# Spreading the interleaved shared-MLP and routing work on the tensor engine over more attention steps, with a retuned step table

A Trainium2 kernel in raw Bass, reviewed for correctness before it was run.

## The reference

~~~python
import numpy as np
import jax
import jax.numpy as jnp
def _softmax(x, axis=-1):
    return jax.nn.softmax(x, axis=axis)
def _gelu(x):
    return jax.nn.gelu(x, approximate=True)
def _silu(x):
    return jax.nn.silu(x)
def _sigmoid(x):
    return jax.nn.sigmoid(x)
def _layernorm(x, axis=-1, eps=1e-05):
    m = jnp.mean(x, axis=axis, keepdims=True)
    v = jnp.var(x, axis=axis, keepdims=True)
    return (x - m) / jnp.sqrt(v + eps)
def _scatter_add(tgt, idx, src, axis=0):
    return tgt.at[idx].add(src)
def _segment_sum(src, seg, n):
    return jax.ops.segment_sum(src, seg, n)
kernel_name = 'mk_hybrid_d1_jaxref_r8_8d0e67'
def setup_inputs(seed: int=0):
    np.random.seed(seed)
    _w = jnp.asarray
    def _L0_attn_a_setup():
        import math
        import jax, jax.numpy as jnp
        import numpy as np
        B, T, C = (2, 256, 256)
        H, G = (16, 4)
        D = C // H
        KV = G * D
        SOFT_CAP = 50.0
        EPS = 1e-06
        def _rmsnorm(x, w):
            rms = jnp.linalg.norm(x, axis=-1, keepdims=True) / math.sqrt(x.shape[-1])
            return w * (x / (rms + EPS))
        def _rotary_tables(seq_len, dim):
            inv_freq = 1.0 / 10000.0 ** (jnp.arange(0, dim, 2, dtype=jnp.float32) / dim)
            t = jnp.arange(seq_len, dtype=jnp.float32)
            freqs = jnp.outer(t, inv_freq)
            return (jnp.cos(freqs), jnp.sin(freqs))
        def _apply_rope(x, cos, sin):
            d = x.shape[-1] // 2
            x1, x2 = (x[..., :d], x[..., d:])
            c = cos[None, :, None, :]
            s = sin[None, :, None, :]
            return jnp.concatenate([x1 * c + x2 * s, -x1 * s + x2 * c], axis=-1)
        key = jax.random.key(seed)
        ks = jax.random.split(key, 5)
        s = 1.0 / math.sqrt(C)
        return {'x': jax.random.normal(ks[0], (B, T, C), jnp.float32), 'Wq': jax.random.normal(ks[1], (C, C), jnp.float32) * s, 'Wk': jax.random.normal(ks[2], (KV, C), jnp.float32) * s, 'Wv': jax.random.normal(ks[3], (KV, C), jnp.float32) * s, 'Wo': jax.random.normal(ks[4], (C, C), jnp.float32) * s, 'bo': jnp.zeros((C,), jnp.float32), 'q_norm_w': jnp.ones((D,), jnp.float32), 'k_norm_w': jnp.ones((D,), jnp.float32)}
    _L0_attn_a_in = _L0_attn_a_setup()
    def _L0_attn_b_setup():
        import jax, jax.numpy as jnp
        import numpy as np
        C = 8.0
        B, S, D = (4, 512, 256)
        key = jax.random.key(seed)
        k1, k2, k3, k4 = jax.random.split(key, 4)
        x = jax.random.normal(k1, (B, S, D), dtype=jnp.float32)
        std = 1.0 / np.sqrt(D)
        Wa = jax.random.normal(k2, (D, D), dtype=jnp.float32) * std
        Wx = jax.random.normal(k3, (D, D), dtype=jnp.float32) * std
        ba = jnp.zeros((D,), dtype=jnp.float32)
        bx = jnp.zeros((D,), dtype=jnp.float32)
        u = jax.random.uniform(k4, (D,), minval=0.9, maxval=0.999, dtype=jnp.float32)
        Lam = -jnp.log(u ** (-1.0 / C) - 1.0)
        return {'x': x, 'Wa': Wa, 'Wx': Wx, 'ba': ba, 'bx': bx, 'Lam': Lam}
    _L0_attn_b_in = _L0_attn_b_setup()
    def _L0_ffn_setup():
        import jax, jax.numpy as jnp
        import numpy as np
        TOP_K = 6
        N_GROUP = 8
        TOPK_GROUP = 3
        CAPACITY = 96
        RSF = 1.0
        key = jax.random.key(seed)
        ks = jax.random.split(key, 8)
        B, S, H = (1, 512, 256)
        E, M = (64, 176)
        MS = 352
        sc = 0.02
        return {'hidden_states': jax.random.normal(ks[0], (B, S, H), jnp.float32), 'gate_weight': jax.random.normal(ks[1], (E, H), jnp.float32) * sc, 'Wg': jax.random.normal(ks[2], (E, M, H), jnp.float32) * sc, 'Wu': jax.random.normal(ks[3], (E, M, H), jnp.float32) * sc, 'Wd': jax.random.normal(ks[4], (E, H, M), jnp.float32) * sc, 'Sg': jax.random.normal(ks[5], (MS, H), jnp.float32) * sc, 'Su': jax.random.normal(ks[6], (MS, H), jnp.float32) * sc, 'Sd': jax.random.normal(ks[7], (H, MS), jnp.float32) * sc}
    _L0_ffn_in = _L0_ffn_setup()
    _d = {'L0_attn_a_x': _L0_attn_a_in['x'], 'L0_attn_a_Wq': _L0_attn_a_in['Wq'], 'L0_attn_a_Wk': _L0_attn_a_in['Wk'], 'L0_attn_a_Wv': _L0_attn_a_in['Wv'], 'L0_attn_a_Wo': _L0_attn_a_in['Wo'], 'L0_attn_a_bo': _L0_attn_a_in['bo'], 'L0_attn_a_q_norm_w': _L0_attn_a_in['q_norm_w'], 'L0_attn_a_k_norm_w': _L0_attn_a_in['k_norm_w'], 'L0_attn_b_Wa': _L0_attn_b_in['Wa'], 'L0_attn_b_Wx': _L0_attn_b_in['Wx'], 'L0_attn_b_ba': _L0_attn_b_in['ba'], 'L0_attn_b_bx': _L0_attn_b_in['bx'], 'L0_attn_b_Lam': _L0_attn_b_in['Lam'], 'L0_ffn_gate_weight': _L0_ffn_in['gate_weight'], 'L0_ffn_Wg': _L0_ffn_in['Wg'], 'L0_ffn_Wu': _L0_ffn_in['Wu'], 'L0_ffn_Wd': _L0_ffn_in['Wd'], 'L0_ffn_Sg': _L0_ffn_in['Sg'], 'L0_ffn_Su': _L0_ffn_in['Su'], 'L0_ffn_Sd': _L0_ffn_in['Sd']}
    _x0 = _d['L0_attn_a_x']
    _d['L0_attn_a_x'] = jax.random.normal(jax.random.fold_in(jax.random.key(seed), 1), (1, 2048, 256), dtype=_x0.dtype)
    del _x0
    return _d
def reference(L0_attn_a_x, L0_attn_a_Wq, L0_attn_a_Wk, L0_attn_a_Wv, L0_attn_a_Wo, L0_attn_a_bo, L0_attn_a_q_norm_w, L0_attn_a_k_norm_w, L0_attn_b_Wa, L0_attn_b_Wx, L0_attn_b_ba, L0_attn_b_bx, L0_attn_b_Lam, L0_ffn_gate_weight, L0_ffn_Wg, L0_ffn_Wu, L0_ffn_Wd, L0_ffn_Sg, L0_ffn_Su, L0_ffn_Sd):
    def _L0_attn_a_ref(x, Wq, Wk, Wv, Wo, bo, q_norm_w, k_norm_w):
        import math
        import jax, jax.numpy as jnp
        import numpy as np
        B, T, C = (2, 256, 256)
        H, G = (16, 4)
        D = C // H
        KV = G * D
        SOFT_CAP = 50.0
        EPS = 1e-06
        def _rmsnorm(x, w):
            rms = jnp.linalg.norm(x, axis=-1, keepdims=True) / math.sqrt(x.shape[-1])
            return w * (x / (rms + EPS))
        def _rotary_tables(seq_len, dim):
            inv_freq = 1.0 / 10000.0 ** (jnp.arange(0, dim, 2, dtype=jnp.float32) / dim)
            t = jnp.arange(seq_len, dtype=jnp.float32)
            freqs = jnp.outer(t, inv_freq)
            return (jnp.cos(freqs), jnp.sin(freqs))
        def _apply_rope(x, cos, sin):
            d = x.shape[-1] // 2
            x1, x2 = (x[..., :d], x[..., d:])
            c = cos[None, :, None, :]
            s = sin[None, :, None, :]
            return jnp.concatenate([x1 * c + x2 * s, -x1 * s + x2 * c], axis=-1)
        b, t, c = x.shape
        q = (x @ Wq.T).reshape(b, t, H, D)
        k = (x @ Wk.T).reshape(b, t, G, D)
        v = (x @ Wv.T).reshape(b, t, G, D)
        cos, sin = _rotary_tables(t, D)
        q = _apply_rope(_rmsnorm(q, q_norm_w), cos, sin)
        k = _apply_rope(_rmsnorm(k, k_norm_w), cos, sin)
        q = q.transpose(0, 2, 1, 3)
        k = jnp.repeat(k.transpose(0, 2, 1, 3), H // G, axis=1)
        v = jnp.repeat(v.transpose(0, 2, 1, 3), H // G, axis=1)
        att = jnp.einsum('bhqd,bhkd->bhqk', q, k) / math.sqrt(D)
        causal = jnp.tril(jnp.ones((t, t), bool))
        att = jnp.where(causal[None, None], att, -jnp.inf)
        att = SOFT_CAP * jnp.tanh(att / SOFT_CAP)
        att = jax.nn.softmax(att, axis=-1)
        y = jnp.einsum('bhqk,bhkd->bhqd', att, v)
        y = y.transpose(0, 2, 1, 3).reshape(b, t, c)
        return y @ Wo.T + bo
    def _L0_attn_b_ref(x, Wa, Wx, ba, bx, Lam):
        import jax, jax.numpy as jnp
        import numpy as np
        C = 8.0
        B, S, D = (4, 512, 256)
        r = jax.nn.sigmoid(jnp.einsum('bsd,hd->bsh', x, Wa) + ba)
        i = jax.nn.sigmoid(jnp.einsum('bsd,hd->bsh', x, Wx) + bx)
        log_a = -C * jax.nn.softplus(-Lam) * r
        a = jnp.exp(log_a)
        u = jnp.sqrt(1.0 - a ** 2) * (i * x)
        a_t = jnp.moveaxis(a, 1, 0)
        u_t = jnp.moveaxis(u, 1, 0)
        def step(h, au):
            at, ut = au
            h = at * h + ut
            return (h, h)
        h0 = jnp.zeros((x.shape[0], x.shape[2]), dtype=x.dtype)
        _, y = jax.lax.scan(step, h0, (a_t, u_t))
        return jnp.moveaxis(y, 0, 1)
    def _L0_ffn_ref(hidden_states, gate_weight, Wg, Wu, Wd, Sg, Su, Sd):
        import jax, jax.numpy as jnp
        import numpy as np
        TOP_K = 6
        N_GROUP = 8
        TOPK_GROUP = 3
        CAPACITY = 96
        RSF = 1.0
        B, S, H = hidden_states.shape
        E, M, _ = Wg.shape
        K, NG, TG, C = (TOP_K, N_GROUP, TOPK_GROUP, CAPACITY)
        x = hidden_states.reshape(-1, H)
        T = x.shape[0]
        logits = x.astype(jnp.float32) @ gate_weight.astype(jnp.float32).T
        scores = jax.nn.softmax(logits, axis=-1)
        group_scores = scores.reshape(T, NG, E // NG).max(axis=-1)
        _, gidx = jax.lax.top_k(group_scores, TG)
        gmask = jnp.zeros((T, NG), scores.dtype).at[jnp.arange(T)[:, None], gidx].set(1.0)
        smask = jnp.repeat(gmask, E // NG, axis=1)
        tmp_scores = jnp.where(smask > 0, scores, 0.0)
        topk_w, topk_i = jax.lax.top_k(tmp_scores, K)
        topk_w = topk_w * RSF
        flat = topk_i.reshape(-1)
        oh = jax.nn.one_hot(flat, E, dtype=jnp.int32)
        pos = jnp.sum(jnp.cumsum(oh, axis=0) * oh, axis=-1) - 1
        slot = flat * C + jnp.minimum(pos, C - 1)
        tok = jnp.arange(T * K) // K
        buf = jnp.zeros((E * C, H), x.dtype).at[slot].set(x[tok]).reshape(E, C, H)
        g = jnp.einsum('ech,emh->ecm', buf, Wg)
        u = jnp.einsum('ech,emh->ecm', buf, Wu)
        out = jnp.einsum('ecm,ehm->ech', jax.nn.silu(g) * u, Wd).reshape(E * C, H)
        yk = out[slot].reshape(T, K, H)
        y = jnp.sum(yk * topk_w[..., None].astype(yk.dtype), axis=1)
        shared = jax.nn.silu(x @ Sg.T) * (x @ Su.T) @ Sd.T
        return (y + shared).reshape(B, S, H)
    x = L0_attn_a_x
    x = x + _L0_attn_a_ref(_layernorm(x, axis=-1), L0_attn_a_Wq, L0_attn_a_Wk, L0_attn_a_Wv, L0_attn_a_Wo, L0_attn_a_bo, L0_attn_a_q_norm_w, L0_attn_a_k_norm_w)
    x = x + _L0_ffn_ref(_layernorm(x, axis=-1), L0_ffn_gate_weight, L0_ffn_Wg, L0_ffn_Wu, L0_ffn_Wd, L0_ffn_Sg, L0_ffn_Su, L0_ffn_Sd)
    x = x + _L0_attn_b_ref(_layernorm(x, axis=-1), L0_attn_b_Wa, L0_attn_b_Wx, L0_attn_b_ba, L0_attn_b_bx, L0_attn_b_Lam)
    x = x + _L0_ffn_ref(_layernorm(x, axis=-1), L0_ffn_gate_weight, L0_ffn_Wg, L0_ffn_Wu, L0_ffn_Wd, L0_ffn_Sg, L0_ffn_Su, L0_ffn_Sd)
    return x
_drawn_inputs = setup_inputs
def setup_inputs(seed=0):
    import zlib
    import numpy as np
    out = dict(_drawn_inputs(seed))
    spreads = {'L0_attn_a_bo': (0.0, 0.1),
     'L0_attn_a_q_norm_w': (1.0, 0.558),
     'L0_attn_a_k_norm_w': (1.0, 0.6),
     'L0_attn_b_ba': (0.0, 0.641),
     'L0_attn_b_bx': (0.0, 0.395)}
    factors = {'L0_ffn_gate_weight': 8.0, 'L0_ffn_Wg': 8.0, 'L0_ffn_Wu': 8.0, 'L0_ffn_Wd': 8.0}
    for name, (base, spread) in spreads.items():
        noise = np.random.default_rng([zlib.crc32(name.encode()), seed]).standard_normal(out[name].shape)
        drawn = base * np.exp(spread * noise) if base else spread * noise
        out[name] = jnp.asarray(drawn.astype(out[name].dtype))
    for name, factor in factors.items():
        out[name] = (out[name] * factor).astype(out[name].dtype)
    return out
~~~

## The kernel before

This version passed the check below.

Parts that the change does not touch are left out, as marked.

~~~python
from contextlib import ExitStack
import numpy as np
import concourse.bass as bass
from concourse import mybir
F32 = mybir.dt.float32
BF16 = mybir.dt.bfloat16
U32 = mybir.dt.uint32
I32 = mybir.dt.int32
ALU = mybir.AluOpType
ACT = mybir.ActivationFunctionType
AX = mybir.AxisListType
P = 128
T, C = 2048, 256
NT = T // P
CT = 4
NC = NT // CT
CW = CT * P
CH = C // P
H, G, D = 16, 4, 16
HG = H // G
QK = H + G
NPART = 6
SOFT_CAP = 50.0
E, M, CAP, TOPK, NGRP, TOPG = 64, 176, 96, 6, 8, 3
MH = M // 2
MS = 352
SMS = [(0, 128), (128, 256), (256, MS)]
SC = len(SMS)
EU = 8
EH = 4
NH = E // EH
RW = C + E + 4
VCOL = C + E
NACC = 4
YROWS = NACC * T + E
NXP = 2
K0 = NC - 1
QR = 24
BIG, YBIG = 8192.0, 16384.0
GATES = (0, 2, 1, 3)
ZW = 688
VW = 32
LN_EPS, RMS_EPS = 1e-5, 1e-6
# ... lines 44 to 70 left out
def hybrid_kernel(nc, x_d, wqkv_d, wo_d, bo_d, nw_d, gate_d, wgu_d, wd_d, sgu_d, sd_d, wab_d, bab_d,
                  const_d, cs_d, out_d, where):
    with ExitStack() as whole:
        def sem(name):
            return whole.enter_context(nc.semaphore(name))
        def keep(name, shape, dt=F32):
            return whole.enter_context(nc.sbuf_tensor(name, shape, dt))
        buf_d = [nc.dram_tensor(f"expert_in{f}", [E * CAP, RW], F32).ap() for f in range(2)]
        y_d = [nc.dram_tensor(f"expert_out{f}", [YROWS, C], F32).ap() for f in range(2)]
        buf_e = [b.rearrange("(e s) c -> s e c", s=CAP) for b in buf_d]
        xn_d = nc.dram_tensor("normed", [T, C], F32).ap()
        PS = whole.enter_context(nc.psum_tensor("PS", [P, 8, 512], F32))
        X = keep("X", [P, NT, C])
# ... lines 84 to 92 left out
        sgu = keep("sgu", [P, CH, 2 * MS])
        sd = keep("sd", [P, SC, C])
        WovT = keep("WovT", [E, T])
        tri = keep("tri", [P, P], BF16)
        onesb = keep("onesb", [P, P], BF16)
        xp = [keep(f"xp{i}", [P, CT, RW]) for i in range(NXP)]
        didx = [keep(f"didx{i}", [P, CT, TOPK], U32) for i in range(NXP)]
        red = keep("red", [P, CT])
        rsum = keep("rsum", [P, CT])
# ... lines 102 to 113 left out
        sth = keep("sth", [P, 2, CW])
        sact = keep("sact", [P, SC, CW])
        shared_space = keep("shared_space", [P, NT * QK * D])
        qk = shared_space[:].rearrange("p (t h d) -> p t h d", t=NT, h=QK)
# ... lines 118 to 121 left out
        sta = shared_space[:, 7 * CT * E:7 * CT * E + CW]
        def const(name):
            return consts[:, where[name][0]:where[name][1]]
        x_loaded = [sem(f"x_loaded{c}") for c in range(NC)]
# ... lines 126 to 130 left out
        bab_loaded, wab_loaded = map(sem, ("bab_loaded", "wab_loaded"))
        tails_psum, tails_ready, parts_ready, spare_psum, spare_taken = map(
            sem, ("tails_psum", "tails_ready", "parts_ready", "spare_psum", "spare_taken"))
        scores_ready, tanh_done, exp_done, probs_used, av_copied = map(
            sem, ("scores_ready", "tanh_done", "exp_done", "probs_used", "av_copied"))
# ... lines 136 to 140 left out
        shared_psum, shared_tanh, shared_act, shared_out, shared_added = map(
            sem, ("shared_psum", "shared_tanh", "shared_act", "shared_out", "shared_added"))
        dispatched = [sem(f"dispatched{i}") for i in range(NXP)]
        stored = [sem(f"stored{i}") for i in range(NXP)]
        last_index, last_rows, last_stored = map(sem, ("last_index", "last_rows", "last_stored"))
        w_ld = [sem(f"expert_weights{i}") for i in range(EU)]
# ... lines 147 to 221 left out
        def slot_values(dve, k):
            b, c = k % NXP, k % NC
            dve.scalar_tensor_tensor(nov, slot, CAP - 1.5, selb[:], ALU.is_lt, ALU.mult)
            dve.tensor_tensor(val, bcast(const("base"), 1, [P, CT, E]), slot, ALU.subtract)
            dve.drain()
            dve.tensor_tensor(val, val, nov, ALU.mult)
            dve.tensor_tensor(xp[b][:, :, C:C + E], wsel, nov, ALU.mult)
            dve.tensor_copy(xp[b][:, :, VCOL], const("ycode")[:, CT * c:CT * (c + 1)])
        def overflow(dve):
            dve.tensor_tensor(tw[:, :, E:2 * E], selb[:], nov, ALU.subtract)
# ... lines 232 to 235 left out
        def destination_rows(dve, k):
            return dve.tensor_scalar(didx[k % NXP][:], v8[:, :, 0:TOPK], -1.0, BIG, ALU.mult, ALU.add)
        def overflow_weights(dve, k):
            b, c = k % NXP, k % NC
            dve.tensor_tensor(tw[:, :, E:2 * E], tw[:, :, E:2 * E], bcast(const("tok")[:, CT * c:CT * (c + 1)], 2, [P, CT, E]), ALU.mult)
            return dve.tensor_tensor(tw[:, :, 0:E], wsel, xp[b][:, :, C:C + E], ALU.subtract)
        def dispatch_rows(pool, k):
            f, b = k // NC, k % NXP
            pool.wait_ge(rows_ready, k + 1)
            pool.wait_ge(routed, k + 1)
            for r in range(CT):
                for j in range(TOPK):
                    pool.indirect_dma_start(
                        out=buf_d[f], out_offset=bass.IndirectOffsetOnAxis(ap=didx[b][:, r, j:j + 1], axis=0),
                        in_=xp[b][:, r, :], in_offset=None, bounds_check=E * CAP - 1, oob_is_err=False)\
                        .then_inc(dispatched[b], 16)
        def store_normed(sp, k):
            sp.wait_ge(rows_ready, k + 1)
            sp.dma_start(xn_d.rearrange("(i p) c -> p i c", p=P)[:, (k % NC) * CT:(k % NC + 1) * CT, :],
                         xp[k % NXP][:, :, 0:C]).then_inc(stored[k % NXP], 16)
        with ExitStack() as ctx:
            def sb(name, shape, dt=F32):
                return ctx.enter_context(nc.sbuf_tensor(name, shape, dt))
# ... lines 259 to 272 left out
            rb = sb("rb", [P, CT, QK, D])
            ms = sb("ms", [P, CT * QK])
            ri = sb("ri", [P, CT * QK])
            rt = sb("rt", [P, CT * QK])
            QT = sb("QT", [NPART * D, QR, CW], BF16)
            KT = sb("KT", [NPART * D, G, T], BF16)
            V = sb("V", [P, G, NT, VW])
            tails = sb("tails", [P, G, NT])
            PR = sb("PR", [P, 3, HG, CW])
            av = sb("av", [P, 2, CW])
            rd = sb("rd", [P, CT, HG])
            ya = sb("ya", [P, CT, C])
            xna = [sact[:, 0:2, :].rearrange("p m (q n) -> p (m q) n", q=2), sth[:].rearrange("p m (q n) -> p (m q) n", q=2)]
            xnaT = [xnT, av]
            vrep = ya[:, 0:2, :].rearrange("p a (g j d) -> p (a g) j d", g=2, j=HG)
            yT = av
            zero = sb("zero", [P, ZW])
            S0, AV0, BG0 = 0, 4, 6
            block = ctx.enter_context(nc.Block())
            def first_step(c, g):
                return G * sum(CT * (i + 1) for i in range(c)) + g * CT * (c + 1)
            def cols(c, s):
                return max(0, s - CT * c) * P
            routed_in = (2, 3, 3)
            route_at = (dict(rows=11, logits=13, shared=(18, 34, 41), place=24, over=43, down=45),
                        dict(rows=11, logits=13, shared=(15, 22, 24), place=19, over=26, down=28),
                        dict(rows=34, logits=38, shared=(40, 47, 49), place=45, over=53, down=55))
            turned_values = ((6, 10, 14), (10, 18, 26), (16, 29, 39), (20, 36, 51))
            turned_heads = (31, 31, 32, 32, 33, 36, 36, 37, 37, 38)
            gate_piece, logits_piece = {}, {}
            @block.sync
            def _(sp):
                xt = x_d.rearrange("(i p) c -> p i c", p=P)
                sp.dma_start(X[:, 0:CT, :], xt[:, 0:CT, :]).then_inc(x_loaded[0], 16)
                sp.dma_start(consts[:], const_d).then_inc(c_loaded, 16)
                sp.dma_start(wqkv[:], wqkv_d).then_inc(w_loaded, 16)
                for c in range(1, NC):
                    sp.dma_start(X[:, CT * c:CT * (c + 1), :], xt[:, CT * c:CT * (c + 1), :]).then_inc(x_loaded[c], 16)
                sp.dma_start(cs[:], cs_d).then_inc(r_loaded, 16)
                sp.dma_start(nw[:], nw_d).then_inc(r_loaded, 16)
                sp.dma_start(bo[:], bo_d).then_inc(bo_loaded, 16)
                sp.dma_start(wo[:], wo_d).then_inc(wo_loaded, 16)
                for dst, src in ((wgate, gate_d), (sgu, sgu_d), (sd, sd_d)):
                    sp.dma_start(dst[:], src).then_inc(weights2_loaded, 16)
                sp.wait_ge(zero_ready, 1)
                sp.wait_ge(x_loaded[NC - 1], 16)
                for f in range(2):
                    for table, width in ((buf_d[f], 2 * RW), (y_d[f], ZW)):
                        flat = table.rearrange("r c -> (r c)").rearrange("(p n z) -> p n z", p=P, z=width)
                        sp.dma_start(flat, zero[:, 0:width].unsqueeze(1).to_broadcast([P, flat.shape[1], width])).then_inc(cleared, 16)
                for k in range(K0):
# ... lines 324 to 340 left out
            def _(pe):
                pe.wait_ge(c_loaded, 16)
                for c in range(NC):
                    pe.wait_ge(xna_ready, c + 1)
                    if c >= 2:
                        pe.wait_ge(xnaT_ready, c - 1)
                    for h in range(CH):
                        for r in range(CT):
                            last = pe.transpose(PS[:, 2 * (c % 2) + h, r * P:(r + 1) * P], xna[c % 2][:, r, h * P:(h + 1) * P], const("ident"))
                    last.then_inc(xnaT_psum, 1)
                    pe.wait_ge(xnaT_ready, c + 1)
                    if c == 0:
                        pe.wait_ge(w_loaded, 16)
                    for r in range(CT):
                        if c:
                            pe.wait_ge(qkv_copied, CT * (c - 1) + r + 1)
                        for h in range(CH):
                            last = pe.matmul(PS[:, 4 + r, 0:(H + 2 * G) * D], xnaT[c % 2][:, h, r * P:(r + 1) * P], wqkv[:, h, :],
                                             start=(h == 0), stop=(h == CH - 1))
                        last.then_inc(qkv_psum, 1)
                pe.wait_ge(qkv_copied, NT)
                for j in range(NT):
                    last = pe.matmul(PS[:, 0, 0:G * VW], consts[:, where["wide"][0] + P - j:where["wide"][0] + 2 * P - j],
                                     V[:, :, j, :], start=(j == 0), stop=(j == NT - 1))
                last.then_inc(sums_psum, 1)
                pieces = 0
                heads_piece, divided_piece, output_piece, rows_piece = {}, {}, {}, {}
                def spare_bank():
                    nonlocal pieces
                    if pieces >= 2:
                        pe.wait_ge(spare_taken, pieces - 1)
                    pieces += 1
                    return BG0 + (pieces - 1) % 2
                def turn_heads(c, a):
                    if a == 0:
                        pe.wait_ge(parts_ready, c + 1)
                    bank = PS[:, spare_bank(), :].bitcast(BF16)
                    for hh in range(2):
                        for r in range(CT):
                            last = pe.transpose(bank[0:NPART * D, hh * CW + r * P:hh * CW + (r + 1) * P],
                                                parts[:, r, 2 * a + hh, :, :].rearrange("p s d -> p (s d)"), identb[:])
                    last.then_inc(spare_psum, 1)
                    heads_piece[c] = pieces
                def turn_values(c, g):
                    bank = spare_bank()
                    pe.wait_ge(av_copied, c * G + g + 1)
                    for r in range(CT):
                        last = pe.transpose(PS[:, bank, r * P:(r + 1) * P], av[:, g % 2, r * P:(r + 1) * P], const("ident"))
                    last.then_inc(spare_psum, 1)
                    divided_piece[c] = pieces
                def turn_heads_out(c, h):
                    bank = spare_bank()
                    pe.wait_ge(spare_taken, divided_piece[c])
                    for r in range(CT):
                        last = pe.transpose(PS[:, bank, r * P:(r + 1) * P], ya[:, r, h * P:(h + 1) * P], const("ident"))
                    last.then_inc(spare_psum, 1)
                    output_piece[c] = pieces
                def project(c, r):
                    bank = spare_bank()
                    pe.wait_ge(spare_taken, output_piece[c])
                    if c == 0 and r == 0:
                        pe.wait_ge(wo_loaded, 16)
                    for h in range(CH):
                        last = pe.matmul(PS[:, bank, 0:C], yT[:, h, r * P:(r + 1) * P], wo[:, h, :],
                                         start=(h == 0), stop=(h == CH - 1))
                    last.then_inc(spare_psum, 1)
                def turn_rows(k):
                    pe.wait_ge(rows_ready, k + 1)
                    for h in range(CH):
                        bank = spare_bank()
                        for r in range(CT):
                            last = pe.transpose(PS[:, bank, r * P:(r + 1) * P], xp[k % NXP][:, r, h * P:(h + 1) * P], const("ident"))
                        last.then_inc(spare_psum, 1)
                    rows_piece[k] = pieces
                def logits(k):
                    if k == 0:
                        pe.wait_ge(weights2_loaded, 48)
                    bank = spare_bank()
                    pe.wait_ge(spare_taken, rows_piece[k])
                    for r in range(CT):
                        for h in range(CH):
                            last = pe.matmul(PS[:, bank, r * E:(r + 1) * E], xnT[:, h, r * P:(r + 1) * P], wgate[:, h, :],
                                             start=(h == 0), stop=(h == CH - 1))
                    last.then_inc(spare_psum, 1)
                    logits_piece[k] = pieces
                def shared_in(k, m):
                    lo, hi = SMS[m]
                    for j in range(2):
                        bank = spare_bank()
                        for h in range(CH):
                            last = pe.matmul(PS[0:hi - lo, bank, :], sgu[:, h, MS * j + lo:MS * j + hi],
                                             xnT[:, h, :], start=(h == 0), stop=(h == CH - 1))
                        last.then_inc(spare_psum, 1)
                        if j == 0:
                            gate_piece[k, m] = pieces
                def place(k):
                    bank = spare_bank()
                    pe.wait_ge(early_sel, k + 1)
                    for r in range(CT):
                        for j in range(r + 1):
                            pe.matmul(PS[:, bank, r * E:(r + 1) * E], onesb[:] if j < r else tri[:], selb[:, j, :],
                                      start=(j == 0), stop=(j == r), skip_group_check=True)
                    for j in range(CT):
                        last = pe.matmul(PS[:, bank, CT * E:(CT + 1) * E], onesb[:], selb[:, j, :], start=(j == 0), stop=(j == CT - 1),
                                         skip_group_check=True)
                    last.then_inc(spare_psum, 1)
                def turn_over(k):
                    bank = spare_bank()
                    pe.wait_ge(early_tw, k + 1)
                    for r in range(CT):
                        last = pe.transpose(PS[:, bank, r * P:(r + 1) * P], tw[:, r, :], const("ident"))
                    last.then_inc(spare_psum, 1)
                def shared_down(k, i):
                    bank = spare_bank()
                    pe.wait_ge(spare_taken, gate_piece[k, SC - 1] + 1)
                    for r in range(2):
                        for m in range(SC):
                            w = SMS[m][1] - SMS[m][0]
                            last = pe.matmul(PS[:, bank, r * C:(r + 1) * C], sact[0:w, m, (2 * i + r) * P:(2 * i + r + 1) * P],
                                             sd[0:w, m, :], start=(m == 0), stop=(m == SC - 1), skip_group_check=True)
                    last.then_inc(spare_psum, 1)
                def route(k, u, at):
                    if u == at["rows"]:
                        turn_rows(k)
                    if u == at["logits"]:
                        logits(k)
                    for m in range(SC):
                        if u == at["shared"][m]:
                            shared_in(k, m)
                    if u == at["place"]:
                        place(k)
                    if u == at["over"]:
                        turn_over(k)
                    for i in range(2):
                        if u == at["down"] + i:
                            shared_down(k, i)
                def scores(c, g, s):
                    n = first_step(c, g) + s
                    lo, diagonal = cols(c, s), s >= CT * c
                    for pr in range(2):
                        if n:
                            pe.wait_ge(tanh_done, 2 * n + pr - 1)
                        for hh in range(2):
                            bank = S0 + 2 * pr + hh
                            last = pe.matmul(PS[:, bank, lo:CW], KT[:, g, s * P:(s + 1) * P],
                                             QT[:, (H * c + g * HG + 2 * pr + hh) % QR, lo:CW], start=True, stop=not diagonal, skip_group_check=True)
                            if diagonal:
                                last = pe.matmul(PS[:, bank, lo:lo + P], identb[:], negm[:], start=False, stop=True, skip_group_check=True)
                        last.then_inc(scores_ready, 1)
                def values(c, g, s):
                    n, unit = first_step(c, g) + s, c * G + g
                    pe.wait_ge(exp_done, n + 1)
                    if s == 0 and unit >= 2:
                        pe.wait_ge(av_copied, unit - 1)
                    for j in range(HG):
                        last = pe.matmul(PS[VW * j:VW * (j + 1), AV0 + unit % 2, cols(c, s):CW], V[:, g, s, :],
                                         PR[:, n % 3, j, cols(c, s):CW], start=(s == 0), stop=(s == CT * (c + 1) - 1),
                                         tile_position=(0, VW * j), skip_group_check=True)
                    last.then_inc(probs_used, 1)
                def earlier(c, g, s, back):
# ... lines 501 to 508 left out
                for g in range(G):
                    last = pe.matmul(PS[:, AV0 + 1, g * NT:(g + 1) * NT], ya[:, g // 2, (g % 2) * P:(g % 2 + 1) * P], const("tail"),
                                     start=True, stop=True, skip_group_check=True)
                last.then_inc(tails_psum, 1)
                pe.wait_ge(spare_taken, heads_piece[0])
                for c in range(NC):
                    for g in range(G):
                        for s in range(CT * (c + 1)):
                            n = first_step(c, g) + s
                            u = g * CT * (c + 1) + s
                            if s == 0 and g == 0 and c:
                                pe.wait_ge(spare_taken, heads_piece[c])
                            if n == 5:
                                pe.wait_ge(tails_ready, 1)
                            scores(c, g, s)
                            if n >= 2:
                                values(*earlier(c, g, s, 2))
                            if c and g == 0:
                                if s == 2:
                                    turn_values(c - 1, G - 1)
                                if s == 4:
                                    turn_heads_out(c - 1, 0)
                                    turn_heads_out(c - 1, 1)
                                if s >= 5 and s < 8:
                                    project(c - 1, s - 5)
                                if s == 7:
                                    project(c - 1, 3)
                            if g and u == turned_values[c][g - 1]:
                                turn_values(c, g - 1)
                            if c == 0:
                                if g == 2 and s == 3:
                                    turn_heads(1, 0)
                                    turn_heads(1, 1)
                                if g == 3:
                                    turn_heads(1, 2 * s + 2)
                                    turn_heads(1, 2 * s + 3)
                            if c == 1 and g >= 2 and s >= 3:
                                turn_heads(2, (g - 2) * 5 + s - 3)
                            if c == 2:
                                for a in range(QK // 2):
                                    if u == turned_heads[a]:
                                        turn_heads(3, a)
                            for k in range(K0):
                                if c == routed_in[k]:
                                    route(k, u, route_at[k])
                for back in (2, 1):
                    values(*earlier(NC, 0, 0, back))
                turn_values(NC - 1, G - 1)
                for h in range(CH):
                    turn_heads_out(NC - 1, h)
                for r in range(CT):
                    project(NC - 1, r)
            @block.scalar
            def _(act):
# ... lines 563 to 574 left out
                def tanhs(c, g, s):
# ... lines 576 to 578 left out
                    for pr in range(2):
                        act.wait_ge(scores_ready, 2 * n + pr + 1)
                        act.activation(PR[:, n % 3, 2 * pr:2 * pr + 2, cols(c, s):CW], PS[:, S0 + 2 * pr:S0 + 2 * pr + 2, cols(c, s):CW], ACT.Tanh,
                                       scale=1.0 / (SOFT_CAP * D ** 0.5)).then_inc(tanh_done, 1)
                def exps(n, lo):
                    act.wait_ge(tanh_done, 2 * n + 2)
                    act.activation(PR[:, n % 3, :, lo:CW], PR[:, n % 3, :, lo:CW], ACT.Exp, scale=SOFT_CAP).then_inc(exp_done, 1)
                def row_exps(k):
                    act.wait_ge(spare_taken, logits_piece[k])
                    act.activation(ex, ex, ACT.Exp).then_inc(early_exps, 1)
                def shared(k, m):
                    n = k * SC + m
                    w = SMS[m][1] - SMS[m][0]
                    act.wait_ge(spare_psum, gate_piece[k, m])
                    if n >= 2:
                        act.wait_ge(spare_taken, gate_piece[(n - 2) // SC, (n - 2) % SC])
                    act.activation(sth[0:w, n % 2, :], PS[0:w, BG0 + (gate_piece[k, m] - 1) % 2, :], ACT.Tanh, scale=0.5)\
                       .then_inc(early_tanh, 1)
                lo = None
                for c in range(NC):
                    for g in range(G):
                        for s in range(CT * (c + 1)):
                            u = g * CT * (c + 1) + s
                            tanhs(c, g, s)
                            if lo is not None:
                                exps(first_step(c, g) + s - 1, lo)
                            lo = cols(c, s)
                            for k in range(K0):
                                if c == routed_in[k]:
                                    if u == route_at[k]["shared"][0]:
                                        row_exps(k)
                                    for m in range(SC):
                                        if u == route_at[k]["shared"][m] + 1:
                                            shared(k, m)
                exps(first_step(NC, 0) - 1, lo)
            @block.vector
            def _(dve):
# ... lines 616 to 675 left out
                def split(c):
# ... lines 677 to 693 left out
                    dve.tensor_copy(slot(4, H, QK), ra[:, :, H:QK, :]).then_inc(parts_ready, 1)
                pieces = 0
                def spare_bank():
                    nonlocal pieces
                    pieces += 1
                    dve.wait_ge(spare_psum, pieces)
                    return BG0 + (pieces - 1) % 2
                def take_heads(c, a):
                    bank = PS[0:NPART * D, spare_bank(), :].bitcast(BF16).rearrange("p (a n) -> p a n", a=2)
                    q = (H * c + 2 * a) % QR
                    dst = QT[:, q:q + 2, :] if a < H // 2 else KT[:, 2 * a - H:2 * a - H + 2, CW * c:CW * (c + 1)]
                    dve.tensor_copy(dst, bank).then_inc(spare_taken, 1)
                def take_sums(c, g):
                    unit = c * G + g
                    dve.wait_ge(probs_used, first_step(c, g) + CT * (c + 1))
                    if unit >= 2:
                        dve.wait_ge(spare_psum, turned_at[unit - 2])
                    dve.tensor_tensor(av[:, g % 2, :].rearrange("p (r n) -> p r n", r=CT),
                                      PS[:, AV0 + unit % 2, :].rearrange("p (r n) -> p r n", r=CT),
                                      tails[:, g, CT * c:CT * (c + 1)].unsqueeze(2).to_broadcast([P, CT, P]), ALU.add).then_inc(av_copied, 1)
                turned_at = []
                def divide(c, g):
                    bank = spare_bank()
                    turned_at.append(pieces)
                    heads = PS[:, bank, :].rearrange("p (r j d) -> p r j d", r=CT, j=HG)
                    dve.reciprocal(rd[:], heads[:, :, :, D])
                    dve.drain()
                    dve.tensor_tensor(ya[:, :, g * HG * D:(g + 1) * HG * D].rearrange("p r (j d) -> p r j d", j=HG), heads[:, :, :, 0:D],
                                      rd[:].unsqueeze(3).to_broadcast([P, CT, HG, D]), ALU.mult).then_inc(spare_taken, 1)
                def take_output(c, h):
                    bank = spare_bank()
                    dve.tensor_copy(yT[:, h, :], PS[:, bank, :]).then_inc(spare_taken, 1)
                def add_output(c, r):
                    bank = spare_bank()
                    if r == 0:
                        dve.wait_ge(bias_added, c + 1)
                    xt = X[:, CT * c + r, :]
                    dve.tensor_tensor(xt, xt, PS[:, bank, 0:C], ALU.add).then_inc(spare_taken, 1)
                def norm_rows(k):
                    b = k % NXP
                    dve.drain()
                    row_statistics(dve, k)
                    if k >= NXP:
                        dve.wait_ge(dispatched[b], 16 * CT * TOPK * (k // NXP))
                        dve.wait_ge(stored[b], 16 * (k // NXP))
                    for r in range(CT):
                        last = normed(dve, k, r, xp[b][:, r, 0:C])
                    last.then_inc(rows_ready, 1)
                def take_rows(k):
                    for h in range(CH):
                        bank = spare_bank()
                        dve.tensor_copy(xnT[:, h, :], PS[:, bank, :]).then_inc(spare_taken, 1)
                def shift(k):
                    bank = spare_bank()
                    shifted(dve, PS[:, bank, 0:CT * E].rearrange("p (r e) -> p r e", r=CT)).then_inc(spare_taken, 1)
                def shared(k, m):
                    w = SMS[m][1] - SMS[m][0]
                    bank = spare_bank()
                    dve.wait_ge(early_tanh, k * SC + m + 1)
                    if k and m == 0:
                        dve.drain()
                    dve.scalar_tensor_tensor(sta[0:w, :], sth[0:w, (k * SC + m) % 2, :], 1.0, PS[0:w, bank, :], ALU.add, ALU.mult)\
                       .then_inc(spare_taken, 1)
                    bank = spare_bank()
                    dve.drain()
                    dve.scalar_tensor_tensor(sact[0:w, m, :], PS[0:w, bank, :], 0.5, sta[0:w, :], ALU.mult, ALU.mult)\
                       .then_inc(spare_taken, 1)
                def choose(k):
                    dve.wait_ge(early_exps, k + 1)
# ... lines 763 to 765 left out
                def destinations(k):
# ... lines 767 to 770 left out
                    bank = spare_bank()
                    counted(dve, PS[:, bank, :]).then_inc(spare_taken, 1)
                    slot_values(dve, k)
                    overflow(dve)
                    destination_rows(dve, k).then_inc(routed, 1)
                    overflow_weights(dve, k).then_inc(early_tw, 1)
                def take_over(k):
                    bank = spare_bank()
                    dve.tensor_copy(WovT[:, CW * k:CW * (k + 1)], PS[0:E, bank, :])
                    dve.tensor_reduce(runlast[:, 1:2], PS[E:2 * E, bank, :], AX.X, ALU.max).then_inc(spare_taken, 1)
                    dve.drain()
                    dve.tensor_tensor(runlast[:, 0:1], runlast[:, 0:1], runlast[:, 1:2], ALU.max)
                    dve.drain()
                def shared_add(k):
                    for i in range(2):
                        bank = spare_bank()
                        xc = X[:, CT * k + 2 * i:CT * k + 2 * i + 2, :].rearrange("p r n -> p (r n)")
                        dve.tensor_tensor(xc, xc, PS[:, bank, :], ALU.add).then_inc(spare_taken, 1)
                dve.memset(onesb[:], 1.0)
                dve.memset(gs[:, :, NGRP:2 * NGRP], -5.0)
# ... lines 791 to 917 left out
        WGU = keep("WGU", [P, EU, CH, 2 * M])
        WD = keep("WD", [MH, EU, 2, C])
        XE = keep("XE", [CAP, 2, EH, RW])
        XT = keep("XT", [P, 2, EH, CH, CAP])
# ... lines 922 to 927 left out
        GB = keep("GB", [P, CT, NACC * C])
# ... lines 929 to 1040 left out
        def _(pe):
            def turn_rows(k):
                pe.wait_ge(rows_ready, k + 1)
                if k >= NC:
# ... lines 1045 to 1048 left out
                last.then_inc(rowsT_psum, 1)
            def logits(k):
                n = k - K0
                pe.wait_ge(rowsT_ready, n + 1)
# ... lines 1053 to 1059 left out
                last.then_inc(logits_psum, 1)
            def shared_in(k, m):
                n = k - K0
                lo, hi = SMS[m]
                if m:
                    pe.wait_ge(shared_act, n * SC + m)
                elif n:
                    pe.wait_ge(shared_added, n)
# ... lines 1068 to 1072 left out
            def shared_down(k):
                pe.wait_ge(shared_act, (k - K0 + 1) * SC)
                for r in range(CT):
                    for m in range(SC):
# ... lines 1077 to 1079 left out
                last.then_inc(shared_out, 1)
            def place(k):
                n = k - K0
                pe.wait_ge(sel_ready, n + 1)
# ... lines 1084 to 1099 left out
            def experts(f):
# ... lines 1101 to 1116 left out
                def gate_up(e):
# ... lines 1118 to 1126 left out
                    last.then_inc(gu_psum, 1)
                def down(e):
                    i = f * E + e
                    pe.wait_ge(act_ready, i + 1)
# ... lines 1131 to 1144 left out
            def combine(f, c):
# ... lines 1146 to 1154 left out
                for r in range(CT):
# ... lines 1156 to 1159 left out
                    pe.matmul(acc, WovT[:, (CT * c + r) * P:(CT * c + r + 1) * P], O95[:], start=False, stop=True,
                              skip_group_check=True).then_inc(sum_psum, 1)
            def gates(c):
                pe.wait_ge(xr_ready, c + 1)
# ... lines 1164 to 1222 left out
        def _(act):
            act.wait_ge(lam_abs, 1)
            act.activation(lam[:, 1, :], lam[:, 0, :], ACT.Exp, scale=-1.0).then_inc(lam_exp, 1)
            def turned_rows(k):
                n = k - K0
                act.wait_ge(rowsT_psum, n + 1)
                if n:
                    act.wait_ge(shared_psum, n * SC)
                act.activation(xnT[:], PS[:, T0:T0 + 2, :], ACT.Copy).then_inc(rowsT_ready, 1)
            def scores(k):
                act.wait_ge(shifted_ready, k - K0 + 1)
# ... lines 1234 to 1323 left out
        def _(dve):
            dve.memset(hc[:], 0.0)
            dve.wait_ge(bab_loaded, 16)
            L = bab[:, 2, :]
# ... lines 1328 to 1352 left out
            def norm_rows(k):
                b = k % NXP
                row_statistics(dve, k % NC)
                dve.wait_ge(dispatched[b], 16 * CT * TOPK * (k // NXP))
                dve.wait_ge(stored[b], 16 * (k // NXP))
                if k - NXP >= K0:
                    dve.wait_ge(rowsT_psum, k - NXP - K0 + 1)
                for r in range(CT):
                    last = normed(dve, k % NC, r, xp[b][:, r, 0:C])
# ... lines 1362 to 1513 left out
def kernel(**inputs):
# ... lines 1515 to 1540 left out
    for name, a in laid:
        arrays[f"in_{name}"] = a = np.ascontiguousarray(a)
        args.append(nc.dram_tensor(f"in_{name}", a.shape, mybir.dt.from_np(a.dtype), kind="ExternalInput").ap())
    args.append(nc.dram_tensor("out", (T, C), F32, kind="ExternalOutput").ap())
# ... lines 1545 to 1548 left out
~~~

## The change

While attention runs, the tensor engine slips the routing and shared-expert work of the first three row chunks between score steps, through two spare PSUM banks. The change cuts that work into smaller portions: one transposed half per step, one gate or up product per step, one row block of the down product per step, and the fourth output projection moved one step later where a chunk has room. `route_at` is retuned so that the thinner portions still finish in time. The aim is to keep the scores flowing to the scalar engine with shorter interruptions.

~~~diff
--- before.py
+++ after.py
@@ -293,11 +293,11 @@
                 return G * sum(CT * (i + 1) for i in range(c)) + g * CT * (c + 1)
             def cols(c, s):
                 return max(0, s - CT * c) * P
             routed_in = (2, 3, 3)
-            route_at = (dict(rows=11, logits=13, shared=(18, 34, 41), place=24, over=43, down=45),
+            route_at = (dict(rows=11, logits=14, shared=(18, 34, 40), place=24, over=42, down=43),
                         dict(rows=11, logits=13, shared=(15, 22, 24), place=19, over=26, down=28),
-                        dict(rows=34, logits=38, shared=(40, 47, 49), place=45, over=53, down=55))
+                        dict(rows=34, logits=38, shared=(40, 46, 48), place=45, over=52, down=54))
             turned_values = ((6, 10, 14), (10, 18, 26), (16, 29, 39), (20, 36, 51))
             turned_heads = (31, 31, 32, 32, 33, 36, 36, 37, 37, 38)
             gate_piece, logits_piece = {}, {}
             @block.sync
@@ -363,9 +363,9 @@
                     last = pe.matmul(PS[:, 0, 0:G * VW], consts[:, where["wide"][0] + P - j:where["wide"][0] + 2 * P - j],
                                      V[:, :, j, :], start=(j == 0), stop=(j == NT - 1))
                 last.then_inc(sums_psum, 1)
                 pieces = 0
-                heads_piece, divided_piece, output_piece, rows_piece = {}, {}, {}, {}
+                heads_piece, divided_piece, output_piece, rows_piece, down_bank = {}, {}, {}, {}, {}
                 def spare_bank():
                     nonlocal pieces
                     if pieces >= 2:
                         pe.wait_ge(spare_taken, pieces - 1)
@@ -403,15 +403,14 @@
                     for h in range(CH):
                         last = pe.matmul(PS[:, bank, 0:C], yT[:, h, r * P:(r + 1) * P], wo[:, h, :],
                                          start=(h == 0), stop=(h == CH - 1))
                     last.then_inc(spare_psum, 1)
-                def turn_rows(k):
+                def turn_rows(k, h):
                     pe.wait_ge(rows_ready, k + 1)
-                    for h in range(CH):
-                        bank = spare_bank()
-                        for r in range(CT):
-                            last = pe.transpose(PS[:, bank, r * P:(r + 1) * P], xp[k % NXP][:, r, h * P:(h + 1) * P], const("ident"))
-                        last.then_inc(spare_psum, 1)
+                    bank = spare_bank()
+                    for r in range(CT):
+                        last = pe.transpose(PS[:, bank, r * P:(r + 1) * P], xp[k % NXP][:, r, h * P:(h + 1) * P], const("ident"))
+                    last.then_inc(spare_psum, 1)
                     rows_piece[k] = pieces
                 def logits(k):
                     if k == 0:
                         pe.wait_ge(weights2_loaded, 48)
@@ -422,18 +421,17 @@
                             last = pe.matmul(PS[:, bank, r * E:(r + 1) * E], xnT[:, h, r * P:(r + 1) * P], wgate[:, h, :],
                                              start=(h == 0), stop=(h == CH - 1))
                     last.then_inc(spare_psum, 1)
                     logits_piece[k] = pieces
-                def shared_in(k, m):
+                def shared_in(k, m, j):
                     lo, hi = SMS[m]
-                    for j in range(2):
-                        bank = spare_bank()
-                        for h in range(CH):
-                            last = pe.matmul(PS[0:hi - lo, bank, :], sgu[:, h, MS * j + lo:MS * j + hi],
-                                             xnT[:, h, :], start=(h == 0), stop=(h == CH - 1))
-                        last.then_inc(spare_psum, 1)
-                        if j == 0:
-                            gate_piece[k, m] = pieces
+                    bank = spare_bank()
+                    for h in range(CH):
+                        last = pe.matmul(PS[0:hi - lo, bank, :], sgu[:, h, MS * j + lo:MS * j + hi],
+                                         xnT[:, h, :], start=(h == 0), stop=(h == CH - 1))
+                    last.then_inc(spare_psum, 1)
+                    if j == 0:
+                        gate_piece[k, m] = pieces
                 def place(k):
                     bank = spare_bank()
                     pe.wait_ge(early_sel, k + 1)
                     for r in range(CT):
@@ -450,29 +448,32 @@
                     for r in range(CT):
                         last = pe.transpose(PS[:, bank, r * P:(r + 1) * P], tw[:, r, :], const("ident"))
                     last.then_inc(spare_psum, 1)
                 def shared_down(k, i):
-                    bank = spare_bank()
-                    pe.wait_ge(spare_taken, gate_piece[k, SC - 1] + 1)
-                    for r in range(2):
-                        for m in range(SC):
-                            w = SMS[m][1] - SMS[m][0]
-                            last = pe.matmul(PS[:, bank, r * C:(r + 1) * C], sact[0:w, m, (2 * i + r) * P:(2 * i + r + 1) * P],
-                                             sd[0:w, m, :], start=(m == 0), stop=(m == SC - 1), skip_group_check=True)
-                    last.then_inc(spare_psum, 1)
+                    if i % 2 == 0:
+                        down_bank[k] = spare_bank()
+                        pe.wait_ge(spare_taken, gate_piece[k, SC - 1] + 1)
+                    for m in range(SC):
+                        w = SMS[m][1] - SMS[m][0]
+                        last = pe.matmul(PS[:, down_bank[k], (i % 2) * C:(i % 2 + 1) * C], sact[0:w, m, i * P:(i + 1) * P],
+                                         sd[0:w, m, :], start=(m == 0), stop=(m == SC - 1), skip_group_check=True)
+                    if i % 2:
+                        last.then_inc(spare_psum, 1)
                 def route(k, u, at):
-                    if u == at["rows"]:
-                        turn_rows(k)
+                    for h in range(CH):
+                        if u == at["rows"] + h:
+                            turn_rows(k, h)
                     if u == at["logits"]:
                         logits(k)
                     for m in range(SC):
-                        if u == at["shared"][m]:
-                            shared_in(k, m)
+                        for j in range(2):
+                            if u == at["shared"][m] + j:
+                                shared_in(k, m, j)
                     if u == at["place"]:
                         place(k)
                     if u == at["over"]:
                         turn_over(k)
-                    for i in range(2):
+                    for i in range(CT):
                         if u == at["down"] + i:
                             shared_down(k, i)
                 def scores(c, g, s):
                     n = first_step(c, g) + s
@@ -530,9 +531,11 @@
                                     turn_heads_out(c - 1, 0)
                                     turn_heads_out(c - 1, 1)
                                 if s >= 5 and s < 8:
                                     project(c - 1, s - 5)
-                                if s == 7:
+                                if s == 7 and c == 1:
+                                    project(c - 1, 3)
+                                if s == 8:
                                     project(c - 1, 3)
                             if g and u == turned_values[c][g - 1]:
                                 turn_values(c, g - 1)
                             if c == 0:
~~~

## The check

The check is the build for the chip, then a run in the instruction-level simulator with its race detector on. The run must end, and the outputs must be finite and agree with the reference within bounds. The ways it can end:

A. it passes
B. a data race: two accesses to the same memory (SBUF, PSUM or DRAM) that nothing orders, a PSUM bank conflict among them
C. a semaphore race: a wait that different increments can meet, or an increment or clear that is not ordered with a wait and can change what the wait sees
D. deadlock or hang: instructions wait on each other for ever, whether the build finds the cycle, the simulator stops, or the run times out
E. NaN or inf turns up in an output or on the way
F. wrong values: finite, but they differ from the reference by more than the check allows
G. a read of memory that was never written or still holds another tile's data, or an access out of bounds
H. the build refuses the kernel: no space, an operand or instruction that the hardware rules do not allow, or a check of the builder such as low-precision accumulation
I. the chip stops the program with an error

## The review, before the run

**Piece order on the spare banks.** This is the largest risk. PE numbers pieces with `pieces`, DVE counts its own, and the only link is `spare_psum`/`spare_taken`. The DVE functions are unchanged and still take both halves of `take_rows`, both banks of `shared` and both of `shared_add` back to back. Any piece that slips between two new halves would therefore be misread.

Chunk 2 (u = 0..47) after the change:
- Values turn 2, heads out 4, projections 5, 6, 7, 8.
- Rows 11 and 12, logits 14, values 16, shared0 18/19, place 24, values 29.
- Heads 31–33, shared1 34/35, heads 36–38, values 39.
- Shared2 40/41, over 42, down 43–46.

Chunk 3 (u = 0..63), first part:
- Projections end at 8, rows 11/12, logits 13.
- Shared0 15/16, place 19, values 20, shared1 22/23, shared2 24/25.
- Over 26, down 28–31.

Chunk 3, second part:
- Rows 34/35, values 36, logits 38, shared0 40/41, place 45.
- Shared1 46/47, shared2 48/49, values 51, over 52, down 54–57.

Nothing lands between two halves, and the sequence equals the old one in both chunks. The last steps, 46 and 57, lie inside their chunks. For chunk 1, `s == 7 and c == 1` keeps the old place, since s never reaches 8 there. For chunks 2 and 3 the fourth projection is issued exactly once, at s = 8.

**Counts.** Each k still makes 2 + 1 + 6 + 1 + 1 + 2 = 13 pieces. `shared_down` takes a bank only for even i and increments only for odd i, which gives two increments for four calls.

**The half-filled down bank.** The bank stays open across two steps. DVE reads it only after the increment on the odd call. PE refills a bank only after `pe.wait_ge(spare_taken, pieces - 1)`. Each 256-column group starts and stops within one call. The second `start` clears written bits but not the first half's finished data, exactly as before. Indices agree: `i * P` replaces `(2 * i + r) * P`, and `(i % 2) * C` replaces `r * C`.

**sact, xnT, xp.** The wait on `gate_piece[k, SC - 1] + 1` stands before i = 0 and covers the later calls by program order. The next write of `sact` follows a wait for a much later piece. `rows_piece[k]` ends with the second half, so `logits` still waits for both copies into `xnT`.

**yT over av.** The fourth projection reads `yT` one step later. `take_sums(c, 0)` needs the values product that PE issues at u = 13 in chunk 2 or u = 17 in chunk 3. PE reaches that point only after the second rows piece at u = 12, which waits until the fourth projection has been taken. The read is therefore finished before `av` is overwritten.

**Deadlock.** When ACT is held in iteration u, it has done `tanhs(u)` and `exps(u-1)`, so PE can issue the scores and values of step u+1.
- ACT's `shared` at step `shared[m] + 1` needs only the gate piece, issued one step earlier.
- The up half at `shared[m] + 1` waits for the piece before the gate.
- The next piece waits for the gate to be taken, which needs the tanh of that same iteration. A tight case is over at 42 after shared2 at 40/41: PE waits for the gate, and ACT can serve it because `scores` of step 41 is already out.
- Down at 43 waits for the up piece, and the third down call at 45 waits for over.
- `row_exps` at 18, 15 and 40 waits for logits from 14, 13 and 38.

No cycle appears.

**ACT bank and sth.** ACT derives the bank from `gate_piece`, which is still recorded at j = 0. `sth` reuse still waits for the gate two items back.

**Numerics, dtypes and space** are unchanged.

**Least trust.** The DVE step loop is not shown. If it reads `route_at` with different lags per kind of work, the shortened gaps (logits 14 to values 16, values 39 to shared 40, place 45 to shared 46, values 51 to over 52, over 42 to down 43, for example) could change its order. Equal lags or a common one-step delay keep the order, and fixed literals keep it too because PE's order is unchanged.

A 88%, B 3%, C 0.5%, D 4%, E 0.5%, F 3%, G 0.5%, H 0.4%, I 0.1%.

Forecast: A.

## The result

The version failed with a data race.

~~~text
RaceCondition: Single-core race (core 0)
WRITE(shared_space) without proper synchronization with prior op READ(shared_space) which is DVE instruction #486, but this WRITE is only synchronized with DVE instructions through #485.
Prior Instruction I-5298 : DVE TensorScalarPtr out=[dt.float32@sact_set+512:[[1536, 128], [1, 512]]] in=[dt.float32@PS_set+3584:[[4096, 128], [1, 512]], 0.5, dt.float32@shared_space_set+1792:[[5120, 128], [1, 512]]] op0=AluOpType.mult reverse0=False op1=AluOpType.mult reverse1=False apply_transpose=False is_tensor_scalar_addr=False is_scalar_tensor_tensor=True is_tensor_tensor_scan=False negate_second_output=False  update:S[spare_taken]++1
Current Instruction I-5301 : DVE TensorScalarPtr wait:S[early_tanh]>=6 out=[dt.float32@shared_space_set+1792:[[5120, 96], [1, 512]]] in=[dt.float32@sth_set+512:[[1024, 96], [1, 512]], 1, dt.float32@PS_set+3072:[[4096, 96], [1, 512]]] op0=AluOpType.add reverse0=False op1=AluOpType.mult reverse1=False apply_transpose=False is_tensor_scalar_addr=False is_scalar_tensor_tensor=True is_tensor_tensor_scan=False negate_second_output=False  update:S[spare_taken]++1
~~~

## The repair

A later version passed the same check. Against the failing version:

~~~diff
--- before.py
+++ after.py
@@ -747,20 +747,19 @@
                         bank = spare_bank()
                         dve.tensor_copy(xnT[:, h, :], PS[:, bank, :]).then_inc(spare_taken, 1)
                 def shift(k):
                     bank = spare_bank()
                     shifted(dve, PS[:, bank, 0:CT * E].rearrange("p (r e) -> p r e", r=CT)).then_inc(spare_taken, 1)
                 def shared(k, m):
                     w = SMS[m][1] - SMS[m][0]
                     bank = spare_bank()
                     dve.wait_ge(early_tanh, k * SC + m + 1)
-                    if k and m == 0:
-                        dve.drain()
+                    dve.drain()
                     dve.scalar_tensor_tensor(sta[0:w, :], sth[0:w, (k * SC + m) % 2, :], 1.0, PS[0:w, bank, :], ALU.add, ALU.mult)\
                        .then_inc(spare_taken, 1)
                     bank = spare_bank()
                     dve.drain()
                     dve.scalar_tensor_tensor(sact[0:w, m, :], PS[0:w, bank, :], 0.5, sta[0:w, :], ALU.mult, ALU.mult)\
                        .then_inc(spare_taken, 1)
                 def choose(k):
                     dve.wait_ge(early_exps, k + 1)
                     best_experts(dve)
~~~

## Why

The fault is a write-after-read on `sta`, a single scratch buffer in `shared_space`. In `shared(k, m)` the first DVE operation writes `sta[0:w, :]` and the second reads it.

The message identifies the trip. The waited value is `k * SC + m + 1`, and `early_tanh]>=6` with 96 partitions gives k = 1, m = 2. The prior instruction writes `sact` at offset 512, which is m = 1. So the next item's first operation overwrites `sta` while the previous item's second operation is not known to have read it. `shared` has a drain between its own two operations. Before the first one it has only `if k and m == 0:`, so m = 2 gets none. The order had to come from semaphores.

Call the gate piece of item (1, 1) G. Its up piece is G+1. In chunk 3 no piece lies between it and the next item, so the gate of (1, 2) is G+2 and its up is G+3. Before piece N, PE waits for `spare_taken` to reach N-2:

- Piece G+2 waits for G, which is the operation that writes `sta`.
- Piece G+3 waits for G+1, which is the operation that reads `sta`.

DVE's wait on `spare_psum` for the gate therefore covers DVE's work only through G. The other wait is on `early_tanh`, raised by ACT in iteration 25, one step after `shared` = 24. There ACT first runs `tanhs`, which waits for the scores of step 25.

Before the change, PE issued G+2 and G+3 together at step 24, ahead of the scores of step 25. The chain was: `sta` read done, `spare_taken` at G+1, PE issues G+3, scores of 25, ACT's tanh, DVE's write. The order existed by this side path.

After the change, `if u == at["shared"][m] + j:` puts G+3 at step 25. In PE's loop `scores(c, g, s)` comes before `route`, so the scores of 25 now follow G+2 but not G+3. The tanh then proves DVE's pieces taken only through G. That agrees with the tool's statement: synchronised through DVE #485, while the read is #486.

The entry for k = 1 in `route_at` did not change. What matters is the split of `shared_in`. Other items have later pieces between them: `place` precedes m = 1, for k = 0 and k = 1 with other turns as well, and for k = 0 head and value turns precede m = 2. Their waits restore the order. Item (2, 2), at 48/49 right behind 46/47, has the same shape as the failing one. The run stopped at the first report and does not show it.

The repair replaces the conditional drain by an unconditional `dve.drain()` before the write of `sta`. The drain finishes every earlier DVE operation, so the read is complete whatever PE and ACT have proved. This cures the hazard: it supplies the missing order on the engine that does both accesses, and it covers every k and m. The repair changes nothing else. The split of `turn_rows` and `shared_down`, the moved fourth projection and the new `route_at` numbers stay and pass.

The evidence does not settle whether undoing only the split of `shared_in` would also pass (not run). It also does not show the left-out DVE step loop, though the report shows that the detector found nothing in it that orders these two operations.

## On a chip

Nothing shown settles whether a chip would give wrong values. The Trainium skill's VectorE page says that a Vector operation that is not held may start before the previous one has finished, and it measures stale data for a read after a write with no semaphore. This is a write after a read, streamed in the same element order, which that page does not measure, so harm is possible but not demonstrated.

## The review in hindsight

The review missed the fault and gave B 3%. The sentence "Nothing lands between two halves, and the sequence equals the old one in both chunks." is true, but it shows only that no piece is misread. An unchanged sequence of pieces is not proof of unchanged ordering, and the review did not ask further. The pieces had moved relative to `scores`, and PE's waits inside `spare_bank()` also order what ACT and DVE do later.

The buffer check named `sact`, `xnT`, `xp`, `yT`, `av` and `sth`, but never `sta`, although the printed `shared(k, m)` writes and reads it and drains before the write only when `k and m == 0`. Asking what orders the `sta` write of m = 2 after the read of m = 1 would have led to the piece arithmetic.

The deadlock part already held the needed facts: "The up half at `shared[m] + 1` waits for the piece before the gate," and that ACT can serve the tanh because the scores of that step are already out. Read the other way, the second fact says that the tanh no longer waits for the up half.

"Least trust" pointed at the left-out DVE loop, while the deciding lines were printed.

## What to carry to other kernels

When work on one engine is split or moved between steps, list the waits that move with it and ask which other engines' accesses they were ordering by a side path. A handshake over two banks that lags by two pieces proves that the pieces up to two back were taken and says nothing of the last one, so a scratch buffer used by consecutive pieces needs some order besides it: a drain, or a chain of waits that reaches the last piece. For each single-buffered scratch, check the write of the next item against the last read of the previous one even when both run on the same engine: the race detector does not take program order on DVE as enough.
